# A change to a kernel

A Trainium2 kernel in raw Bass. Each change is traced through the code before it is run; then its result is given, and at the end why.

## The inputs

From the reference program:

~~~python
kernel_name = 'mk_decoder_postln_d2_seqx_r4_f9eee0'
~~~

The reference program's inputs, by name, type and shape:

~~~text
x: float32 [8, 256, 256]
ctx_1024: float32 [8, 256, 256]
_lenS2: int32 [8]
mask_Bx1x1xS2_if1: int32 [8, 1, 1, 256]
L0_attn_proj_q: float32 [8, 256, 128]
L0_attn_proj_k: float32 [256, 128]
L0_attn_proj_v: float32 [256, 128]
L0_attn_proj_o: float32 [8, 256, 128]
L0_xattn_W: float32 [256, 256]
L0_xattn_b: float32 [256]
L0_ffn_ln1_w: float32 [256]
L0_ffn_ln2_w: float32 [256]
L0_ffn_wq: float32 [256, 256]
L0_ffn_wk: float32 [256, 256]
L0_ffn_wv: float32 [256, 256]
L0_ffn_wo: float32 [256, 256]
L0_ffn_gate_w: float32 [8, 256]
L0_ffn_w1: float32 [8, 512, 256]
L0_ffn_w2: float32 [8, 256, 512]
L0_ffn_w3: float32 [8, 512, 256]
L1_attn_a: float32 [256]
L1_attn_b: float32 [256]
L1_attn_w_out: float32 [256, 256]
L1_attn_b_out: float32 [256]
L1_xattn_Wv: float32 [256, 256]
L1_xattn_bv: float32 [256]
L1_xattn_Wk: float32 [256, 256]
L1_xattn_bk: float32 [256]
L1_xattn_Wq: float32 [256, 256]
L1_xattn_bq: float32 [256]
L1_xattn_Wo: float32 [256, 256]
L1_xattn_bo: float32 [256]
L1_ffn_Wr: float32 [256, 8]
L1_ffn_br: float32 [8]
L1_ffn_W1: float32 [8, 256, 1024]
L1_ffn_b1: float32 [8, 1024]
L1_ffn_W2: float32 [8, 1024, 256]
L1_ffn_b2: float32 [8, 256]
~~~

## The kernel

This version passes the check below. Parts that the changes do not touch are left out, as marked.

~~~python
from contextlib import ExitStack
import concourse.bass as bass
from concourse import mybir
F32 = mybir.dt.float32
I32 = mybir.dt.int32
U32 = mybir.dt.uint32
ALU = mybir.AluOpType
ACT = mybir.ActivationFunctionType
AX = mybir.AxisListType
P = 128
B = 8
S = 256
D = 256
T2 = S // P
D2 = D // P
H0 = 8
HM = 16
HD = D // HM
E = 8
# ... lines 20 to 22 left out
FT1 = F1 // P
# ... lines 24 to 28 left out
NEG1 = -1e20
U_A = H0 + 1 + HM
U_C = HM
# ... lines 32 to 34 left out
def build(nc, A, out):
    with ExitStack() as ctx:
        def sb(name, shape, dt=F32):
            return ctx.enter_context(nc.sbuf_tensor("s_" + name, shape, dt))
        def sem(name):
            return ctx.enter_context(nc.semaphore(name))
# ... lines 41 to 43 left out
        bank = [ctx.enter_context(nc.psum_tensor(f"bank{i}", [P, 2, 256], F32)) for i in range(8)]
        sc_ps = bank[0:2]
        pt_ps = bank[2:4]
        W_BANK = (bank[4], bank[7])
        F_BANK = (bank[5], bank[6])
# ... lines 49 to 59 left out
        w3 = sb("w3", [P, E, D2, F0])
        w2 = sb("w2", [P, E, FT0, D])
        cw = wq0[:].rearrange("p a (c n) -> p (a c) n", n=D)
        wv1, wk1, wq1, wo1 = (cw[:, 2 * i:2 * i + 2, :] for i in range(4))
        wout = wx
        wr = sb("wr", [P, D2, E])
# ... lines 66 to 82 left out
        bout, bo1, bv1 = bx, ln2w, sb("bv1", [P, D])
        ah = sb("ah", [P, D2])
        av = sb("av", [P, D2])
        bvec = sb("bvec", [P, D2])
        bq1 = sb("bq1", [P, D2])
        bk1 = sb("bk1", [P, D2])
        bke = sb("bke", [P, D2])
        bko = sb("bko", [P, D2])
        br1 = sb("br1", [1, E])
# ... lines 92 to 95 left out
        cT = act_tile("cT")
# ... lines 97 to 100 left out
        probs = [act_tile(f"probs{i}") for i in range(3)]
# ... lines 102 to 105 left out
        xb = act_tile("xb")
# ... lines 107 to 110 left out
        QTm = act_tile("QTm")
        KTe = act_tile("KTe")
        KTo = act_tile("KTo")
        VmP = sb("VmP", [P, T2, D + HD])
        Vm = VmP[:, :, 0:D]
        On = act_tile("On")
        h = act_tile("h")
        n2 = act_tile("n2")
        nmax = sb("nmax", [P, 4, T2])
        rs0 = sb("rs0", [P, 3, T2])
        rr0 = sb("rr0", [P, 3, T2])
        rsm = sb("rsm", [P, T2, HM])
        rrm = sb("rrm", [P, T2, HM])
# ... lines 124 to 130 stand in the diff
        hF = wo0[:].rearrange("p h n -> p (h n)").rearrange("p (f n) -> p f n", n=S)
        mask_i = sb("mask_i", [P, S], I32)
        mask1 = sb("mask1", [P, S])
        class Norm:
# ... lines 135 to 141 left out
        nA, nC, nF = Norm("na"), Norm("nc"), Norm("nf")
# ... lines 143 to 188 left out
        msum = sb("msum", [P, D2])
        lr = sb("lr", [1, E])
        lmx = sb("lmx", [1, 8])
        lmi = sb("lmi", [1, 8], U32)
        x3, x3T, yT, x4, x4T, x5, x5T = x1, tT, nT, x2, xT, h, n2
        qF, kFe, kFo, vF = QTm, KTe, KTo, Vm
        rF, xF = wqm, wkm
# ... lines 196 to 200 left out
        consts = sem("consts")
# ... lines 202 to 204 left out
        cT_in = sem("cT_in")
        w_filled = [sem("w_filled0"), sem("w_filled1")]
        w_copied = [sem("w_copied0"), sem("w_copied1")]
        f_filled = [sem("f_filled0"), sem("f_filled1")]
        f_copied = [sem("f_copied0"), sem("f_copied1")]
        scores = sem("scores")
        smax = sem("smax")
# ... lines 212 to 214 left out
        turned = sem("turned")
# ... lines 216 to 246 left out
        y_out = [sem("y_out0"), sem("y_out1")]
        gi = sem("gi")
        yk_in = sem("yk_in")
# ... lines 250 to 261 stand in the diff
        pick_ok = sem("pick_ok")
        ex_in = sem("ex_in")
        f_r = sem("f_r")
        f_out = sem("f_out")
        out_done = sem("out_done")
        def need(eng, s, n):
            if isinstance(n, int) and n <= 0:
                return
            eng.wait_ge(s, n)
        def apart(eng):
            eng.nop(nofuse=True)
        class Work:
            def __init__(self, banks, filled, copied, per, base):
                self.banks, self.filled, self.copied, self.per, self.base = banks, filled, copied, per, base
            def ps(self, i):
                return self.banks[i % 2]
            def n(self, b, i):
                return b * self.per[i % 2] + (self.base[i % 2] + i // 2)
            def free(self, eng, b, i):
                need(eng, self.copied[i % 2], self.n(b, i))
            def full(self, eng, b, i):
                need(eng, self.filled[i % 2], self.n(b, i) + 1)
            def out(self, eng, b, i):
                need(eng, self.copied[i % 2], self.n(b, i) + 1)
            def fill(self, ins, i):
                ins.then_inc(self.filled[i % 2], 1)
            def copy(self, ins, i):
                ins.then_inc(self.copied[i % 2], 1)
        (CTXW, ATTN0, X1T, XATT, N1T, QM, KM, VM) = range(8, 16)
        HEADS0 = 16
        WA = Work(W_BANK, w_filled, w_copied, (12, 12), (0, 0))
        (OMT, PROJ, N2T, LOGIT, RANK) = range(5, 10)
        F_FIRST = Work(F_BANK, f_filled, f_copied, (5, 5), (0, 0))
        F_NEXT = Work(F_BANK, f_filled, f_copied, (5, 5), (-2, -3))
# ... lines 296 to 306 stand in the diff
        def _(sp):
            for t, name in ((wq0, "wq0"), (wk0, "wk0"), (wv0, "wv0")):
                sp.dma_start(t[:], A[name]).then_inc(w0_in, 16)
            sp.dma_start(xT[:], A["xT"][0]).then_inc(xT_in, 16)
            sp.dma_start(cT[:], A["cT"][0]).then_inc(cT_in, 16)
            sp.dma_start(x[:], A["x"][0]).then_inc(x_in, 16)
            sp.dma_start(lens_i[:], A["lens"].partition_broadcast(P)).then_inc(const_in, 16)
            sp.dma_start(bx[:], A["bx"].partition_broadcast(P)).then_inc(const_in, 16)
            sp.dma_start(ln2w[:], A["ln2w"].partition_broadcast(P)).then_inc(const_in, 16)
            sp.dma_start(bv1[:], A["bv1"].partition_broadcast(P)).then_inc(const_in, 16)
            for t, name in ((ln1w, "ln1w"), (av, "a"), (bvec, "b"), (bq1, "bq1"), (bk1, "bk1"), (br1, "br1"),
                            (wr, "wr")):
                sp.dma_start(t[:], A[name]).then_inc(const_in, 16)
            for t, name in ((wo0, "wo0"), (wx, "wx"), (wqm, "wqm"), (wkm, "wkm"), (wvm, "wvm"), (wom, "wom"),
                            (wg, "wg")):
                sp.dma_start(t[:], A[name]).then_inc(wA_in, 16)
            def residual_out(b):
                sp.wait_ge(hx_ok, b + 1)
                sp.dma_start(hx_d[bass.ds(b, 1)].rearrange("e p n -> p (e n)"),
                             xb[:].rearrange("p a b -> p (a b)")).then_inc(hx_out, 16)
            def loads(b, first, last):
                if not last:
                    FA(b).full(sp, b, 4)
                    sp.dma_start(xT[:], A["xT"][bass.ds(b + 1, 1)].rearrange("e p a n -> p (e a) n")).then_inc(xT_in, 16)
# ... lines 331 to 351 left out
            sp.dma_start(bo1[:], A["bo1"].partition_broadcast(P)).then_inc(wC_in, 16)
# ... lines 353 to 355 left out
            def slot_load(t, p, first):
# ... lines 357 to 361 left out
                sp.dma_start(xg[p], rows_d[bass.ds(row, P)]).then_inc(xg_in[p], 16)
            def slot_store(t, p):
                s = 2 * t + p
                sp.wait_ge(b_ys, s + 1)
                sp.dma_start(y_d[bass.ds(s * P, P)], yo[p]).then_inc(y_out[p], 16)
            for p in range(2):
                slot_load(0, p, True)
            with sp.Fori(0, SLOTS // 2 - 1) as t:
                for p in range(2):
                    slot_load(t + 1, p, False)
                    slot_store(t, p)
            for p in range(2):
                slot_store(SLOTS // 2 - 1, p)
# ... lines 375 to 394 stand in the diff
                sp.dma_start(W1s, A["W1"][bass.ds(e, 1)].rearrange("e p a n -> p (e a) n")).then_inc(ex_in, 16)
                sp.dma_start(W2s, A["W2"][bass.ds(e, 1)].rearrange("e p a n -> p (e a) n")).then_inc(ex_in, 16)
                sp.dma_start(b1s[:], A["b1"][bass.ds(e, 1)].rearrange("e p n -> p (e n)")).then_inc(ex_in, 16)
                sp.dma_start(b2s[:], A["b2"][bass.ds(e, 1)].rearrange("b n -> (b n)").partition_broadcast(P)).then_inc(ex_in, 16)
# ... lines 399 to 413 stand in the diff
        def _(g):
            g.memset(ident[:], 0.0).then_inc(cv, 1)
            g.memset(upper[:], 1.0).then_inc(cv, 1)
            g.memset(ones[:], 1.0).then_inc(consts, 1)
            g.memset(half[:], -0.5).then_inc(consts, 1)
            g.memset(run[:], 0.0).then_inc(consts, 1)
            g.wait_ge(cv, 2)
            g.affine_select(out=ident[:], in_=ident[:], compare_op=ALU.not_equal, fill=1.0, base=0,
                            pattern=[[-1, P]], channel_multiplier=1).then_inc(consts, 1)
            g.affine_select(out=upper[:], in_=upper[:], compare_op=ALU.is_gt, fill=0.0, base=0,
                            pattern=[[1, P]], channel_multiplier=-1).then_inc(consts, 1)
            big = dict(allow_small_or_imprecise_dtypes=True)
            g.iota(ki[:], [[1, S]], base=0, channel_multiplier=0, **big).then_inc(consts, 1)
            g.iota(qi[:], [[P, T2]], base=0, channel_multiplier=1, **big).then_inc(consts, 1)
            g.iota(ei[:], [[1, E]], base=0, channel_multiplier=0, **big).then_inc(consts, 1)
            g.iota(ebase[:], [[REG, E]], base=0, channel_multiplier=0, **big).then_inc(consts, 1)
            g.iota(thr[:], [[P, TOK // P]], base=0, channel_multiplier=0, **big).then_inc(consts, 1)
            g.iota(si[:], [[1, SLOTS]], base=0, channel_multiplier=0, **big).then_inc(consts, 1)
            g.iota(pidx[:], [[1, 1]], base=0, channel_multiplier=1, **big).then_inc(consts, 1)
# ... lines 433 to 435 left out
            def root(n, k):
                g.wait_ge(n.var, k)
                g.tensor_tensor(n.rstd[:], n.ve[:], half[:], ALU.pow).then_inc(n.root, 1)
            pc = sb("pc", [P, 1])
            qn = sb("qn", [P, T2])
            def end(b):
# ... lines 442 to 483 left out
            def gather(b):
                need(g, comb, b)
                need(g, yk_in, 64 * b)
                g.tensor_copy(gidx[:], yu_all[:, bass.ds(b, 1), :].rearrange("p b n -> p (b n)")).then_inc(gi, 1)
                g.wait_ge(gi, b + 1)
                apart(g)
                for t in range(T2):
                    for k in range(2):
# ... lines 492 to 513 stand in the diff
                need(g, f_out, b)
                for t in range(T2):
                    ins = g.tensor_tensor(rF[:, t, :], x5[:, t, :], b2s[:], ALU.add)
                ins.then_inc(f_r, 1)
                root(nF, b + 1)
            for p in range(2):
                g.wait_ge(y_out[p], 16 * (SLOTS // 2))
# ... lines 521 to 531 stand in the diff
                a.wait_ge(smax, nm)
                for t in range(T2):
                    ins = a.activation(dst[:, t, :], src[:, t, :], ACT.Exp, bias=bias[:, t:t + 1], scale=scale,
                                       accum_out=acc(t))
                ins.then_inc(expd, 1)
            def copy_f(b, i):
                FA(b).full(a, b, i)
                ps = FA(b).ps(i)
                if i > 0:
                    ins = a.activation(QT[:, 2 * i - 2:2 * i, :], ps[:], ACT.Copy)
                else:
# ... lines 543 to 554 stand in the diff
            def copy_w(W, b, i, dst):
                W.full(a, b, i)
                W.copy(a.activation(dst, W.ps(i)[:], ACT.Copy), i)
            for i in range(5):
                copy_f(0, i)
            def end(b, i):
# ... lines 561 to 567 left out
            def layer0(b, first, last):
                for i in range(H0 + 3):
                    if i < H0:
                        u = U_A * b + i
                        if i >= 3:
                            a.wait_ge(turned, u - 2)
# ... lines 574 to 592 left out
                for t in range(D2):
                    ins = a.activation(nT[:, t, :], WA.ps(N1T)[:, t, :], ACT.Copy, scale=ln1w[:, t:t + 1])
                WA.copy(ins, N1T)
                WA.full(a, b, QM)
                WA.copy(a.activation(QTm[:], WA.ps(QM)[:], ACT.Copy, scale=1.0 / SQM), QM)
# ... lines 598 to 610 stand in the diff
            layer0(0, True, False)
            with a.Fori(1, B - 1) as b:
                layer0(b, False, False)
# ... lines 614 to 617 left out
            a.activation(ah[:], av[:], ACT.Tanh).then_inc(consts, 1)
            def slot(s, p, first):
# ... lines 620 to 622 left out
                a.activation(xgT[p], bank[p][:, 0, :].rearrange("p (t n) -> p t n", t=2), ACT.Copy).then_inc(b_xs, 1)
# ... lines 624 to 627 left out
            def slot_out(s, p, first):
# ... lines 629 to 631 left out
                a.activation(hidT[p], bank[6][:].rearrange("p a (c n) -> p (a c) n", n=P), ACT.Copy).then_inc(b_ts, 1)
# ... lines 633 to 640 left out
            slots(1)
            with a.Fori(2, SLOTS // 2) as t:
# ... lines 643 to 689 stand in the diff
                return pe.matmul(o, l, rh, start=(k == 0), stop=(k == n - 1))
            def proj(b, i):
                FA(b).free(pe, b, i)
# ... lines 693 to 705 left out
            def turn(W, b, i, src):
                W.free(pe, b, i)
                for t in range(T2):
                    for d in range(D2):
                        ins = pe.transpose(W.ps(i)[:, d, t * P:(t + 1) * P], src[:, t, d * P:(d + 1) * P], ident[:])
                W.fill(ins, i)
            def lin(W, b, i, lT, rh, n=D):
                W.free(pe, b, i)
                for t in range(T2):
                    for d in range(D2):
                        ins = mm(W.ps(i)[:, t, 0:n], lT[:, d, t * P:(t + 1) * P], rh[:, d, :], d, D2)
                W.fill(ins, i)
            def linT(W, b, i, w, xt):
                W.free(pe, b, i)
                for o in range(D2):
                    for d in range(D2):
                        ins = mm(W.ps(i)[:, o, :], w[:, d, o * P:(o + 1) * P], xt[:, d, :], d, D2)
                W.fill(ins, i)
            def turn_probs(src, k, u, ringed):
                if ringed:
                    pe.wait_ge(turned_sb, u - 1)
                for t in range(T2):
# ... lines 728 to 734 stand in the diff
                            pe.wait_ge(expd if W is WA else smax, u_of(i) - 1)
                        j, p0 = i // 8, 32 * ((i % 8) // 2)
                        kk = (ke, ko)[i % 2]
                        for t in range(T2):
                            ins = mm(sc_ps[i % 2][:, t, :], q[p0:p0 + 32, j, t * P:(t + 1) * P], kk[p0:p0 + 32, j, :], 0, 1)
                        ins.then_inc(scores, 1)
                    if 2 <= i < HM + 2:
                        k = i - 2
                        pe.wait_ge(expd, u_of(k) + 1)
# ... lines 744 to 749 stand in the diff
                            for j in range(4):
                                k = 4 * g + j
                                ins = mm(W.ps(i0 + 2 * g)[32 * j:32 * j + 32, 0, :],
                                         VmP[:, m, k * HD:k * HD + 32], ring[k % len(ring)][:, m, :], m, T2)
                        W.fill(ins, i0 + 2 * g)
# ... lines 755 to 762 left out
            pe.wait_ge(consts, 12)
# ... lines 764 to 768 left out
            def end(b, i):
# ... lines 770 to 792 left out
            def layer0(b, first, last):
# ... lines 794 to 841 left out
                pe.wait_ge(expd, u(H0) + 1)
                turn_probs(probs[2], 0, 0, False)
                pe.wait_ge(turned_sb, u(H0) + 1)
# ... lines 845 to 848 left out
                linT(WA, b, QM, wqm, nT)
                linT(WA, b, KM, wkm, nT)
                lin(WA, b, VM, nT, wvm)
                WA.out(pe, b, KM)
                WA.out(pe, b, VM)
# ... lines 854 to 860 stand in the diff
            layer0(B - 1, False, True)
            for i in (0, 2, 6, 8):
                end(B, i)
# ... lines 864 to 912 left out
                slot_up(2 * t + 1, 1, False)
                slot_down(2 * t, 0, False)
# ... lines 915 to 975 stand in the diff
            v.wait_ge(consts, 12)
            idv = ident[:].rearrange("p (g two n) -> p g two n", two=2, n=HD)
            v.tensor_reduce(even[:], idv[:, :, 0, :], AX.XY, ALU.add).then_inc(consts, 1)
            v.tensor_reduce(odd[:], idv[:, :, 1, :], AX.XY, ALU.add).then_inc(consts, 1)
            v.wait_ge(consts, 14)
            v.wait_ge(const_in, 16 * 11)
            v.tensor_scalar(bke[:], bk1[:], even[:, 0:1], None, ALU.mult)
            v.tensor_scalar(bko[:], bk1[:], odd[:, 0:1], None, ALU.mult).then_inc(consts, 1)
            def finish_norm(n, k, src, dst, done, mean=True):
                v.wait_ge(n.root, k + 1)
                for t in range(T2):
                    if mean:
                        ins = v.tensor_scalar(dst[:, t, :], src[:, t, :], n.mv[:, t, 0:1], n.rstd[:, t:t + 1],
                                              ALU.subtract, ALU.mult)
                    else:
                        ins = v.tensor_scalar(dst[:, t, :], src[:, t, :], n.rstd[:, t:t + 1], None, ALU.mult)
                ins.then_inc(done, 1)
            def stats(n, k, ks, src):
                for t in range(T2):
                    ins = v.bn_stats(n.st[:, t, :], src[:, t, :])
                ins.then_inc(n.stats, 1)
                v.wait_ge(n.stats, k + 1)
                apart(v)
                for t in range(T2):
                    ins = v.bn_aggr(n.mv[:, t, :], n.st[:, t, :])
                ins.then_inc(n.mean, 1)
                v.wait_ge(n.mean, ks + 1)
                v.tensor_scalar(n.ve[:], n.mv[:, :, 1], EPS, None, ALU.add).then_inc(n.var, 1)
# ... lines 1004 to 1029 left out
            def head_out(W, b, i0, g, n, ue):
                v.wait_ge(expd, ue)
                hs = slice(4 * g, 4 * g + 4)
                v.reciprocal(rrm[:, :, hs], rsm[:, :, hs]).then_inc(inv_m, 1)
                v.wait_ge(inv_m, 4 * n + (g + 1))
                i = i0 + 2 * g + 1
                W.full(v, b, i)
                for t in range(T2):
                    ins = v.tensor_tensor(On[:, t, 64 * g:64 * g + 64].rearrange("p (h n) -> p h n", n=HD),
                                          W.ps(i)[:, t, 0:P].rearrange("p (h n) -> p h n", n=32)[:, :, 0:HD],
                                          rrm[:, t, hs].unsqueeze(2).broadcast_to([P, 4, HD]), ALU.mult)
                W.copy(ins, i)
# ... lines 1042 to 1213 left out
            v.tensor_reduce(yf[:], ymul[:].rearrange("p t k e -> p (t k) e"), AX.X, ALU.add).then_inc(route_pos, 1)
            v.wait_ge(route_pos, 3 * B + 3)
            link(v.tensor_copy(yu_all[:].rearrange("p b n -> p (b n)"), yf[:]))
            def slot(s, p, first):
# ... lines 1218 to 1220 left out
                v.tensor_tensor(hid[p], bank[3 + 2 * p][:].rearrange("p a b -> p (a b)"), gate[p], ALU.mult).then_inc(b_hid, 1)
# ... lines 1222 to 1233 left out
                slot(2 * t + 1, 1, False)
                slot_y(t, 0, False)
            slots(1)
# ... lines 1237 to 1255 stand in the diff
                v.wait_ge(comb1, 2 * b + 1)
                for t in range(T2):
                    ins = v.scalar_tensor_tensor(r[:, t, :], yk[0][:, t, :], pk[:, t, 0:1], x[:, t, :], ALU.mult, ALU.add)
                ins.then_inc(comb1, 1)
                v.wait_ge(comb1, 2 * b + 2)
                for t in range(T2):
# ... lines 1262 to 1314 stand in the diff
        return np.asarray(w).reshape(2, P, -1).transpose(1, 0, 2)
    def a(name):
        return np.asarray(inputs[name])
    def turned(x):
        return x.reshape(B, S, 2, P).transpose(0, 3, 2, 1)
# ... lines 1320 to 1344 left out
        "wout": tiled(a("L1_attn_w_out").T),
        "bout": a("L1_attn_b_out"),
        "wv1": tiled(a("L1_xattn_Wv")),
        "wk1": tiled(a("L1_xattn_Wk")),
        "wq1": tiled(a("L1_xattn_Wq")),
        "wo1": tiled(a("L1_xattn_Wo")),
# ... lines 1351 to 1354 left out
        "wr": tiled(a("L1_ffn_Wr")),
# ... lines 1356 to 1362 left out
def kernel(**inputs):
# ... lines 1364 to 1366 left out
    arrays, A = {}, {}
    for name, v in lay(inputs).items():
        arrays[f"in_{name}"] = v
        A[name] = nc.dram_tensor(f"in_{name}", v.shape, mybir.dt.from_np(v.dtype), kind="ExternalInput").ap()
# ... lines 1371 to 1374 left out
~~~

## The check

Each version is built for the chip and then run in the instruction-level simulator with its race detector on. The run must end, and the outputs must be finite and agree with the reference within bounds. A version can fail by a data race, a semaphore race, a deadlock, NaN or inf, wrong values, a read of memory that it has not written, or a refusal by the build. The simulator fills memory that was never written with NaN and refuses most reads of bytes that still belong to an earlier tile.

## Change 1, to the kernel above

~~~diff
--- before.py
+++ after.py
@@ -124,7 +124,10 @@
         W1s = QT[:].rearrange("p h n -> p (h n)").rearrange("p (t f) -> p t f", t=D2)
         ring0 = [probsT[i][:] for i in range(2)] + [OT[:, 2 * i:2 * i + 2, :] for i in range(4)]
         ring1 = [w1[:, i, :, 0:S] for i in range(6)]
-        OTq = r
+        OTq0, OTq1 = r, w3[:, 0, :, 0:S]
+        oT = w3[:, 1, :, 0:S]
+        r5 = w3[:, 2, :, 0:S]
+        x4b = w3[:, 3, :, 0:S]
         W2s = OT[:].rearrange("p h n -> p (h n)").rearrange("p (f d) -> p f d", d=D)
         b1s = sb("b1s", [P, FT1])
         b2s = sb("b2s", [P, D])
@@ -250,12 +253,12 @@
         hx_in = sem("hx_in")
         comb1 = sem("comb1")
         comb = sem("comb")
-        c_r = sem("c_r")
         x3_ok = sem("x3_ok")
         scan_ok = sem("scan_ok")
         x4_ok = sem("x4_ok")
         x5_ok = sem("x5_ok")
-        cb = sem("cb")
+        x3b_ok = sem("x3b_ok")
+        x4b_ok = sem("x4b_ok")
         mi_in = sem("mi_in")
         mask1_ok = sem("mask1_ok")
         rt1 = sem("rt1")
@@ -296,11 +299,19 @@
         F_LAST = Work(F_BANK, f_filled, f_copied, (5, 5), (-5, -5))
         def FA(b):
             return F_NEXT if not isinstance(b, int) or 0 < b < B else F_FIRST if b == 0 else F_LAST
-        (K1, V1, X3T, SSM, X4T, Q1) = range(6)
-        HEADS1 = 6
-        (O1T, PROJ1, X5T, ROUTE) = range(14, 18)
-        WC = Work(W_BANK, w_filled, w_copied, (9, 9), (12 * B, 12 * B))
-        FC = Work(F_BANK, f_filled, f_copied, (3, 2), (5 * B, 5 * B))
+        (O1T, PROJ1, X3T, SSM, X5T, ROUTE, X4T, UP, K1, Q1, DOWN, V1) = (0, 1, 2, 3, 4, 5, 6, 7, 11, 12, 13, 14)
+        HEADS1 = 0
+        WC = Work(W_BANK, w_filled, w_copied, (4, 4), (12 * B, 12 * B))
+        BEGIN = (X3T, SSM, X4T, K1, Q1, V1)
+        END = (O1T, PROJ1, X5T, ROUTE, UP, UP + 1, UP + 2, UP + 3, DOWN)
+        class Bodies(Work):
+            def n(self, b, i):
+                if not isinstance(b, int):
+                    return b * self.per[i % 2] + (self.n(1, i) - self.per[i % 2])
+                done = [(c, j) for c in range(-1, B + 1) for j in range(15)
+                        if (j in BEGIN and c + 1 < B) or (j in END and c - 1 >= 0)]
+                return self.base[i % 2] + sum(1 for u in done if u < (b, i) and u[1] % 2 == i % 2)
+        FC = Bodies(F_BANK, f_filled, f_copied, (8, 7), (5 * B, 5 * B))
         U0 = U_A * B
         block = ctx.enter_context(nc.Block())
         @block.sync
@@ -375,20 +386,17 @@
             for p in range(2):
                 sp.wait_ge(y_out[p], 16 * (SLOTS // 2))
             sp.wait_ge(hx_out, 16 * B)
-            def loads_c(b, first):
-                if not first:
-                    sp.wait_ge(comb, b)
-                    WC.full(sp, b - 1, V1)
+            def x_load(b):
                 sp.dma_start(x[:], hx_d[bass.ds(b, 1)].rearrange("e p n -> p (e n)")).then_inc(hx_in, 16)
+            def mask_load(b):
+                sp.dma_start(mask_i[:], A["mask"][bass.ds(b, 1)].rearrange("b n -> (b n)").partition_broadcast(P)).then_inc(mi_in, 16)
+            def cT_load(b):
                 sp.dma_start(cT[:], A["cT"][bass.ds(b, 1)].rearrange("e p a n -> p (e a) n")).then_inc(cT_in, 16)
-                if not first:
-                    sp.wait_ge(mask1_ok, b)
-                sp.dma_start(mask_i[:], A["mask"][bass.ds(b, 1)].rearrange("b n -> (b n)").partition_broadcast(P)).then_inc(mi_in, 16)
             def expert_load(b):
                 sp.wait_ge(pick_ok, b + 1)
                 if not isinstance(b, int) or b > 0:
-                    FC.full(sp, b - 1, 4)
-                    FC.out(sp, b - 1, 3)
+                    FC.full(sp, b, DOWN)
+                    FC.out(sp, b, UP + 3)
                     sp.wait_ge(f_r, b)
                 apart(sp)
                 e = sp.value_load(lmi[0:1, 0:1], min_val=0, max_val=E - 1)
@@ -399,15 +407,29 @@
             def store_c(b):
                 sp.wait_ge(f_out, b + 1)
                 sp.dma_start(out[bass.ds(b, 1)].rearrange("e (a p) n -> p (e a) n", p=P), xF[:]).then_inc(out_done, 16)
-            loads_c(0, True)
-            loads_c(1, False)
-            expert_load(0)
-            with sp.Fori(1, B - 1) as b:
-                loads_c(b + 1, False)
-                store_c(b - 1)
-                expert_load(b)
-            store_c(B - 2)
-            expert_load(B - 1)
+            def body(b, load, expert, store):
+                if load:
+                    sp.wait_ge(comb, b + 2)
+                    x_load(b + 2)
+                if store:
+                    store_c(b - 2)
+                if expert:
+                    expert_load(b - 1)
+                if load:
+                    sp.wait_ge(mask1_ok, b + 2)
+                    mask_load(b + 2)
+                    FC.full(sp, b, V1)
+                    cT_load(b + 2)
+            x_load(0)
+            cT_load(0)
+            mask_load(0)
+            body(-1, True, False, False)
+            body(0, True, False, False)
+            body(1, True, True, False)
+            with sp.Fori(2, B - 2) as b:
+                body(b, True, True, True)
+            for b in range(B - 2, B + 1):
+                body(b, False, True, True)
             store_c(B - 1)
             sp.wait_ge(out_done, 16 * B)
         @block.gpsimd
@@ -492,22 +514,26 @@
                         j = 2 * t + k
                         g.indirect_dma_start(yk[k][:, t, :], None, y_d,
                                              bass.IndirectOffsetOnAxis(ap=gidx[:, j:j + 1], axis=0)).then_inc(yk_in, 16)
-            def layer1(b, first, last):
-                root(nC, 3 * b + 1)
-                if not last:
-                    gather(b + 1)
-                g.wait_ge(x3_ok, b + 1)
-                for t in range(T2):
-                    ins = g.tensor_tensor(xb[:, t, :], x3[:, t, :], bout[:], ALU.add)
-                ins.then_inc(cb, 1)
-                root(nC, 3 * b + 2)
-                g.wait_ge(x4_ok, b + 1)
-                for t in range(T2):
-                    ins = g.tensor_tensor(xb[:, t, :], x4[:, t, :], bo1[:], ALU.add)
-                ins.then_inc(cb, 1)
-                if not first:
+            def body(b, begin, end, more):
+                if begin:
+                    root(nC, 2 * (b + 1) + 1)
+                    if more:
+                        gather(b + 2)
+                    g.wait_ge(x3_ok, b + 2)
+                    for t in range(T2):
+                        ins = g.tensor_tensor(xb[:, t, :], x3[:, t, :], bout[:], ALU.add)
+                    ins.then_inc(x3b_ok, 1)
+                if end:
+                    root(nA, b + 4 * B)
+                if not isinstance(b, int) or 0 <= b < B:
+                    g.wait_ge(x4_ok, b + 1)
+                    for t in range(T2):
+                        ins = g.tensor_tensor(x4b[:, t, :], x4[:, t, :], bo1[:], ALU.add)
+                    ins.then_inc(x4b_ok, 1)
+                if begin:
+                    root(nC, 2 * (b + 1) + 2)
+                if end:
                     ffn_part(b - 1)
-                root(nC, 3 * b + 3)
             def ffn_part(b):
                 g.wait_ge(ex_in, 64 * (b + 1))
                 g.wait_ge(x5_ok, b + 1)
@@ -521,11 +547,14 @@
             g.wait_ge(plan, 17)
             g.wait_ge(wC_in, 16 * 7)
             gather(0)
-            layer1(0, True, False)
-            with g.Fori(1, B - 1) as b:
-                layer1(b, False, False)
-            layer1(B - 1, False, True)
-            ffn_part(B - 1)
+            body(-1, True, False, True)
+            body(0, True, False, True)
+            body(1, True, True, True)
+            with g.Fori(2, B - 2) as b:
+                body(b, True, True, True)
+            body(B - 2, True, True, False)
+            body(B - 1, False, True, False)
+            body(B, False, True, False)
         @block.scalar
         def _(a):
             def exps(src, dst, bias, scale, acc, nm):
@@ -543,12 +572,12 @@
                     a.activation(KT[:], ps[:, 0, :], ACT.Copy)
                     ins = a.activation(V[:], ps[:, 1, :].rearrange("p (t n) -> p t n", t=2), ACT.Copy)
                 FA(b).copy(ins, i)
-            def four_heads(W, b, i0, k):
-                for g in range(HM // 4):
-                    if k == min(4 * g + 6, HM - 1):
-                        if g >= 2:
-                            W.full(a, b, i0 + 2 * g - 3)
-                        copy_half(W, b, i0 + 2 * g, OTq[:, g % 2, :])
+            def four_heads(W, b, i0, i, OTq):
+                if i >= 6 and i % 4 == 2:
+                    g = (i - 6) // 4
+                    if g >= 2:
+                        W.full(a, b, i0 + 2 * g - 3)
+                    copy_half(W, b, i0 + 2 * g, OTq[:, g % 2, :])
             def copy_half(W, b, i, dst):
                 W.full(a, b, i)
                 W.copy(a.activation(dst, W.ps(i)[:, 0, :], ACT.Copy), i)
@@ -598,13 +627,14 @@
                 WA.full(a, b, KM)
                 a.activation(KTe[:], WA.ps(KM)[:], ACT.Copy, scale=even[:, 0:1])
                 WA.copy(a.activation(KTo[:], WA.ps(KM)[:], ACT.Copy, scale=odd[:, 0:1]), KM)
-                for k in range(HM):
-                    u = U_A * b + H0 + 1 + k
-                    if k >= 3:
-                        a.wait_ge(turned, u - 2)
-                    exps(sc_ps[k % 2], probs[k % 3], nmax[:, k % 4], 1.0,
-                         lambda t: rsm[:, t, k:k + 1], u + 1)
-                    four_heads(WA, b, HEADS0, k)
+                for k in range(HM + 3):
+                    if k < HM:
+                        u = U_A * b + H0 + 1 + k
+                        if k >= 3:
+                            a.wait_ge(turned, u - 2)
+                        exps(sc_ps[k % 2], probs[k % 3], nmax[:, k % 4], 1.0,
+                             lambda t: rsm[:, t, k:k + 1], u + 1)
+                    four_heads(WA, b, HEADS0, k, OTq0)
                     if not last and k < 2:
                         copy_f(b + 1, 3 + k)
             a.wait_ge(consts, 14)
@@ -643,47 +673,62 @@
                 slots(t)
             slot_out(SLOTS - 1, 1, False)
             def ffn_up(b, i):
-                FC.full(a, b, i)
+                FC.full(a, b, UP + i)
                 if i == 0:
-                    a.wait_ge(ex_in, 64 * (b + 1))
+                    a.wait_ge(ex_in, 64 * b)
                 for j in range(2):
                     f = 2 * i + j
-                    ins = a.activation(hF[:, f, :], FC.ps(i)[:, j, :], ACT.Relu, bias=b1s[:, f:f + 1])
-                FC.copy(ins, i)
-            def layer1(b, first):
-                WC.full(a, b, K1)
+                    ins = a.activation(hF[:, f, :], FC.ps(UP + i)[:, j, :], ACT.Relu, bias=b1s[:, f:f + 1])
+                FC.copy(ins, UP + i)
+            def keys(b):
+                FC.full(a, b, K1)
                 for t in range(D2):
-                    a.activation(kFe[:, t, :], WC.ps(K1)[:, t, :], ACT.Identity, bias=bke[:, t:t + 1],
+                    a.activation(kFe[:, t, :], FC.ps(K1)[:, t, :], ACT.Identity, bias=bke[:, t:t + 1],
                                  scale=even[:, 0:1])
-                    ins = a.activation(kFo[:, t, :], WC.ps(K1)[:, t, :], ACT.Identity, bias=bko[:, t:t + 1],
+                    ins = a.activation(kFo[:, t, :], FC.ps(K1)[:, t, :], ACT.Identity, bias=bko[:, t:t + 1],
                                        scale=odd[:, 0:1])
-                WC.copy(ins, K1)
-                WC.full(a, b, X3T)
-                for t in range(D2):
-                    ins = a.activation(x3T[:, t, :], WC.ps(X3T)[:, t, :], ACT.Copy, scale=bvec[:, t:t + 1])
-                WC.copy(ins, X3T)
-                copy_w(WC, b, X4T, x4T[:])
-                WC.full(a, b, Q1)
-                for t in range(D2):
-                    ins = a.activation(qF[:, t, :], WC.ps(Q1)[:, t, :], ACT.Identity, bias=bq1[:, t:t + 1])
-                WC.copy(ins, Q1)
-                for k in range(HM):
-                    u = U_C * b + (U0 + k)
-                    exps(probs[k % 3], probs[k % 3], nmax[:, k % 4], -1.0, lambda t: rsm[:, t, k:k + 1], u + 1)
-                    four_heads(WC, b, HEADS1, k)
-                    if not first and k < 4:
-                        ffn_up(b - 1, k)
-                copy_w(WC, b, O1T, x3T[:])
-                WC.full(a, b, X5T)
-                for t in range(D2):
-                    ins = a.activation(x5T[:, t, :], WC.ps(X5T)[:, t, :], ACT.Copy, accum_out=msum[:, t:t + 1])
-                WC.copy(ins, X5T)
+                FC.copy(ins, K1)
+            def between(b, i, begin, end):
+                if end:
+                    if i == 0:
+                        copy_w(FC, b, O1T, oT)
+                    if i == 6:
+                        FC.full(a, b, X5T)
+                        for t in range(D2):
+                            ins = a.activation(x5T[:, t, :], FC.ps(X5T)[:, t, :], ACT.Copy, accum_out=msum[:, t:t + 1])
+                        FC.copy(ins, X5T)
+                    if 12 <= i < 16:
+                        ffn_up(b, i - 12)
+                if begin:
+                    if i == 3:
+                        FC.full(a, b, X3T)
+                        for t in range(D2):
+                            ins = a.activation(x3T[:, t, :], FC.ps(X3T)[:, t, :], ACT.Copy, scale=bvec[:, t:t + 1])
+                        FC.copy(ins, X3T)
+                    if i == 9:
+                        copy_w(FC, b, X4T, x4T[:])
+                    if i == 16:
+                        keys(b)
+                    if i == 17:
+                        FC.full(a, b, Q1)
+                        for t in range(D2):
+                            ins = a.activation(qF[:, t, :], FC.ps(Q1)[:, t, :], ACT.Identity, bias=bq1[:, t:t + 1])
+                        FC.copy(ins, Q1)
+            def body(b, begin, heads, end):
+                for i in range(HM + 3):
+                    if heads and i < HM:
+                        u = U_C * b + (U0 + i)
+                        exps(probs[i % 3], probs[i % 3], nmax[:, i % 4], -1.0, lambda t: rsm[:, t, i:i + 1], u + 1)
+                    if heads:
+                        four_heads(WC, b, HEADS1, i, OTq1)
+                    between(b, i, begin, end)
             a.wait_ge(consts, 16)
-            layer1(0, True)
-            with a.Fori(1, B) as b:
-                layer1(b, False)
-            for i in range(4):
-                ffn_up(B - 1, i)
+            body(-1, True, False, False)
+            body(0, True, True, False)
+            with a.Fori(1, B - 1) as b:
+                body(b, True, True, True)
+            body(B - 1, False, True, True)
+            body(B, False, False, True)
         @block.tensor
         def _(pe):
             def mm(o, l, rh, k, n):
@@ -728,7 +773,7 @@
                     for m in range(T2):
                         ins = pe.transpose(pt_ps[k % 2][:, m, t * P:(t + 1) * P], src[:, t, m * P:(m + 1) * P], ident[:])
                 ins.then_inc(turned, 1)
-            def heads(W, b, u_of, q, ke, ko, ring, i0, between):
+            def heads(W, b, u_of, q, ke, ko, ring, OTq, i0, between, values=None):
                 for i in range(HM + 5):
                     if i < HM:
                         if i >= 2:
@@ -744,6 +789,8 @@
                         turn_probs(probs[k % 3], k, u_of(k), k >= 2)
                     if i >= 6 and i % 4 == 2:
                         g = (i - 6) // 4
+                        if g == 0 and values:
+                            values()
                         pe.wait_ge(turned_sb, u_of(4 * g + 3) + 1)
                         W.free(pe, b, i0 + 2 * g)
                         for m in range(T2):
@@ -854,7 +901,7 @@
                 def between(i):
                     if not last and i < 2:
                         proj(b + 1, 3 + i)
-                heads(WA, b, lambda k: U_A * b + (H0 + 1 + k), QTm, KTe, KTo, ring0, HEADS0, between)
+                heads(WA, b, lambda k: U_A * b + (H0 + 1 + k), QTm, KTe, KTo, ring0, OTq0, HEADS0, between)
             layer0(0, True, False)
             with pe.Fori(1, B - 1) as b:
                 layer0(b, False, False)
@@ -915,61 +962,77 @@
             slot_t(SLOTS - 1, 1, False)
             slot_down(SLOTS - 1, 1, False)
             def ffn_up(b, i):
-                FC.free(pe, b, i)
+                FC.free(pe, b, UP + i)
                 for j in range(2):
                     f = 2 * i + j
                     for d in range(D2):
-                        ins = mm(FC.ps(i)[:, j, :], W1s[:, d, f * P:(f + 1) * P], x5T[:, d, :], d, D2)
-                FC.fill(ins, i)
+                        ins = mm(FC.ps(UP + i)[:, j, :], W1s[:, d, f * P:(f + 1) * P], x5T[:, d, :], d, D2)
+                FC.fill(ins, UP + i)
             def ffn_down(b):
-                FC.out(pe, b, 2)
-                FC.out(pe, b, 3)
+                FC.out(pe, b, UP + 2)
+                FC.out(pe, b, UP + 3)
+                FC.free(pe, b, DOWN)
                 for t in range(T2):
                     for f in range(FT1):
-                        ins = mm(FC.ps(4)[:, t, :], hF[:, f, t * P:(t + 1) * P], W2s[:, f, :], f, FT1)
-                FC.fill(ins, 4)
-            def layer1(b, first):
-                pe.wait_ge(cT_in, 16 * B + 16 * (b + 1))
-                linT(WC, b, K1, wk1, cT)
-                lin(WC, b, V1, cT, wv1)
-                pe.wait_ge(x3_ok, b + 1)
-                turn(WC, b, X3T, x3)
-                pe.wait_ge(scan_ok, b + 1)
-                lin(WC, b, SSM, yT, wout)
-                pe.wait_ge(x4_ok, b + 1)
-                turn(WC, b, X4T, x4)
-                WC.out(pe, b, X4T)
-                linT(WC, b, Q1, wq1, x4T)
-                WC.out(pe, b, Q1)
+                        ins = mm(FC.ps(DOWN)[:, t, :], hF[:, f, t * P:(t + 1) * P], W2s[:, f, :], f, FT1)
+                FC.fill(ins, DOWN)
+            def body(b, begin, with_heads, end):
                 def between(i):
-                    if first:
-                        return
-                    if i < 4:
+                    if end:
                         if i == 0:
+                            WC.out(pe, b - 1, HEADS1 + 7)
+                            turn(FC, b, O1T, On)
+                        if i == 2:
+                            FC.out(pe, b, O1T)
+                            lin(FC, b, PROJ1, oT, wo1)
+                        if i == 6:
+                            pe.wait_ge(x5_ok, b)
+                            turn(FC, b, X5T, x5)
+                        if i == 8:
+                            FC.out(pe, b, X5T)
+                            FC.free(pe, b, ROUTE)
+                            for d in range(D2):
+                                ins = mm(FC.ps(ROUTE)[0:1, 0, 0:E], msum[:, d:d + 1], wr[:, d, :], d, D2)
+                            FC.fill(ins, ROUTE)
+                        if i == 12:
                             pe.wait_ge(ex_in, 64 * b)
-                        ffn_up(b - 1, i)
-                    if i == HM:
-                        ffn_down(b - 1)
-                heads(WC, b, lambda k: U_C * b + (U0 + k), qF, kFe, kFo, ring1, HEADS1, between)
-                WC.out(pe, b, O1T - 1)
-                turn(WC, b, O1T, On)
-                WC.out(pe, b, O1T)
-                lin(WC, b, PROJ1, x3T, wo1)
-                pe.wait_ge(x5_ok, b + 1)
-                turn(WC, b, X5T, x5)
-                WC.out(pe, b, X5T)
-                WC.free(pe, b, ROUTE)
-                for d in range(D2):
-                    ins = mm(WC.ps(ROUTE)[0:1, 0, 0:E], msum[:, d:d + 1], wr[:, d, :], d, D2)
-                WC.fill(ins, ROUTE)
+                        if 12 <= i < 16:
+                            ffn_up(b, i - 12)
+                    if begin:
+                        if i == 3:
+                            pe.wait_ge(x3_ok, b + 2)
+                            turn(FC, b, X3T, x3)
+                        if i == 5:
+                            pe.wait_ge(scan_ok, b + 2)
+                            lin(FC, b, SSM, yT, wout)
+                        if i == 9:
+                            pe.wait_ge(x4_ok, b + 2)
+                            turn(FC, b, X4T, x4)
+                        if i == 16:
+                            pe.wait_ge(cT_in, 16 * B + 16 * (b + 2))
+                            linT(FC, b, K1, wk1, cT)
+                        if i == 17:
+                            FC.out(pe, b, X4T)
+                            linT(FC, b, Q1, wq1, x4T)
+                    if end and i == 19:
+                        ffn_down(b)
+                    if begin and i == 20:
+                        lin(FC, b, V1, cT, wv1)
+                if with_heads:
+                    FC.out(pe, b - 1, K1)
+                    FC.out(pe, b - 1, Q1)
+                    heads(WC, b, lambda k: U_C * b + (U0 + k), qF, kFe, kFo, ring1, OTq1, HEADS1, between,
+                          lambda: FC.out(pe, b - 1, V1))
+                else:
+                    for i in range(HM + 5):
+                        between(i)
             pe.wait_ge(wC_in, 16 * 7)
-            layer1(0, True)
-            with pe.Fori(1, B) as b:
-                layer1(b, False)
-            pe.wait_ge(ex_in, 64 * B)
-            for i in range(4):
-                ffn_up(B - 1, i)
-            ffn_down(B - 1)
+            body(-1, True, False, False)
+            body(0, True, True, False)
+            with pe.Fori(1, B - 1) as b:
+                body(b, True, True, True)
+            body(B - 1, False, True, True)
+            body(B, False, False, True)
         @block.vector
         def _(v):
             v.memset(VmP[:, :, D:D + HD], 0.0)
@@ -1237,19 +1300,7 @@
             with v.Fori(2, SLOTS // 2) as t:
                 slots(t)
             slot_y(SLOTS // 2 - 1, 1, False)
-            def ffn_end(b):
-                FC.full(v, b, 4)
-                v.wait_ge(f_r, b + 1)
-                FC.copy(v.tensor_tensor(rF[:], FC.ps(4)[:], rF[:], ALU.add), 4)
-                FC.out(v, b, 4)
-                stats(nF, b, b, rF)
-                need(v, out_done, 16 * b)
-                finish_norm(nF, b, rF, xF, f_out)
-            def layer1(b, first):
-                v.wait_ge(mi_in, 16 * (b + 1))
-                v.tensor_scalar(mask1[:], mask_i[:], 0.0, NEG1, ALU.is_equal, ALU.mult).then_inc(mask1_ok, 1)
-                WC.full(v, b, V1)
-                WC.copy(v.tensor_tensor(vF, WC.ps(V1)[:], bv1[:].unsqueeze(1).broadcast_to([P, 2, D]), ALU.add), V1)
+            def combine(b):
                 v.wait_ge(yk_in, 64 * (b + 1))
                 v.wait_ge(hx_in, 16 * (b + 1))
                 v.tensor_copy(pk[:].rearrange("p t k -> p (t k)"), pk_all[:, bass.ds(b, 1), :].rearrange("p b n -> p (b n)")).then_inc(comb1, 1)
@@ -1262,53 +1313,97 @@
                     ins = v.scalar_tensor_tensor(r[:, t, :], yk[1][:, t, :], pk[:, t, 1:2], r[:, t, :], ALU.mult, ALU.add)
                 ins.then_inc(comb, 1)
                 v.wait_ge(comb, b + 1)
-                stats(nC, 3 * b, 3 * b, r)
-                finish_norm(nC, 3 * b, r, x3, x3_ok)
-                v.wait_ge(consts, 16)
-                WC.out(v, b, X3T)
-                for t in range(D2):
-                    ins = v.tensor_tensor_scan(yT[:, t, :], ah[:, t:t + 1].broadcast_to([P, S]), x3T[:, t, :], 0.0,
-                                               ALU.mult, ALU.add)
-                ins.then_inc(scan_ok, 1)
-                WC.full(v, b, SSM)
-                v.wait_ge(cb, 2 * b + 1)
-                WC.copy(v.tensor_tensor(r[:], WC.ps(SSM)[:], xb[:], ALU.add), SSM)
-                WC.out(v, b, SSM)
-                stats(nC, 3 * b + 1, 3 * b + 1, r)
-                finish_norm(nC, 3 * b + 1, r, x4, x4_ok)
+                stats(nC, 2 * b, 2 * b, r)
+            def finish_expert(b):
+                need(v, out_done, 16 * b)
+                finish_norm(nF, b, rF, xF, f_out)
+            def mask_of(b):
+                v.wait_ge(smax, U_C * b + U0)
+                v.wait_ge(mi_in, 16 * (b + 1))
+                v.tensor_scalar(mask1[:], mask_i[:], 0.0, NEG1, ALU.is_equal, ALU.mult).then_inc(mask1_ok, 1)
+            def between(b, i, begin, end, out_before):
+                if i == 0:
+                    if begin:
+                        combine(b + 1)
+                    if out_before:
+                        finish_expert(b - 2)
+                if i == 1 and begin:
+                    finish_norm(nC, 2 * (b + 1), r, x3, x3_ok)
+                if i == 3 and end:
+                    v.wait_ge(x4b_ok, b)
+                    FC.full(v, b, PROJ1)
+                    FC.copy(v.tensor_tensor(r5, FC.ps(PROJ1)[:], x4b, ALU.add), PROJ1)
+                    FC.out(v, b, PROJ1)
+                    stats(nA, b + (4 * B - 1), b + (2 * B - 1), r5)
+                if i == 4 and end:
+                    need(v, f_r, b - 1)
+                    finish_norm(nA, b + (4 * B - 1), r5, x5, x5_ok)
+                if i == 4 and begin:
+                    FC.out(v, b, X3T)
+                    for t in range(D2):
+                        ins = v.tensor_tensor_scan(yT[:, t, :], ah[:, t:t + 1].broadcast_to([P, S]), x3T[:, t, :], 0.0,
+                                                   ALU.mult, ALU.add)
+                    ins.then_inc(scan_ok, 1)
+                if i == 6 and begin:
+                    FC.full(v, b, SSM)
+                    v.wait_ge(x3b_ok, b + 2)
+                    FC.copy(v.tensor_tensor(r[:], FC.ps(SSM)[:], xb[:], ALU.add), SSM)
+                    FC.out(v, b, SSM)
+                    stats(nC, 2 * (b + 1) + 1, 2 * (b + 1) + 1, r)
+                if i == 7 and begin:
+                    need(v, x4b_ok, b + 1)
+                    finish_norm(nC, 2 * (b + 1) + 1, r, x4, x4_ok)
+                if i == 9 and end:
+                    FC.full(v, b, ROUTE)
+                    FC.copy(v.scalar_tensor_tensor(lr[:], FC.ps(ROUTE)[0:1, 0, 0:E], 1.0 / S, br1[:], ALU.mult, ALU.add), ROUTE)
+                    FC.out(v, b, ROUTE)
+                    apart(v)
+                    v.max(lmx[:], lr[:]).then_inc(rt1, 1)
+                    v.wait_ge(rt1, b)
+                    apart(v)
+                    v.max_index(lmi[:], lmx[:], lr[:]).then_inc(pick_ok, 1)
+                if i == 16 and begin:
+                    mask_of(b + 1)
+            def last_steps(b, begin, end):
+                if end:
+                    FC.full(v, b, DOWN)
+                    v.wait_ge(f_r, b)
+                    FC.copy(v.tensor_tensor(rF[:], FC.ps(DOWN)[:], rF[:], ALU.add), DOWN)
+                if begin:
+                    FC.full(v, b, V1)
+                    FC.copy(v.tensor_tensor(vF, FC.ps(V1)[:], bv1[:].unsqueeze(1).broadcast_to([P, 2, D]), ALU.add), V1)
+                if end:
+                    FC.out(v, b, DOWN)
+                    stats(nF, b - 1, b - 1, rF)
+            def body(b, begin, heads, end, out_before):
+                if heads:
+                    v.wait_ge(mask1_ok, b + 1)
                 for i in range(HM + 2):
-                    if i < HM:
+                    if heads and i < HM:
                         uu = U_C * b + (U0 + i)
                         if i >= 3:
                             v.wait_ge(turned, uu - 2)
                         masked_max(uu, i, lambda t: mask1[:], 1.0 / SQM, sc_ps[i % 2], probs[i % 3])
-                    if i >= 2:
+                    if heads and i >= 2:
                         k = i - 2
                         copy_ring(WC, b, HEADS1, U_C * b + (U0 + k), k, ring1)
-                    if i >= 9 and i % 4 == 1:
+                    if heads and i >= 9 and i % 4 == 1:
                         g = (i - 9) // 4
                         head_out(WC, b, HEADS1, g, b + B, U_C * b + (U0 + 4 * g + 4))
-                head_out(WC, b, HEADS1, HM // 4 - 1, b + B, U_C * b + (U0 + HM))
-                if not first:
-                    ffn_end(b - 1)
-                v.wait_ge(cb, 2 * b + 2)
-                WC.full(v, b, PROJ1)
-                WC.copy(v.tensor_tensor(r[:], WC.ps(PROJ1)[:], xb[:], ALU.add), PROJ1)
-                WC.out(v, b, PROJ1)
-                stats(nC, 3 * b + 2, 3 * b + 2, r)
-                finish_norm(nC, 3 * b + 2, r, x5, x5_ok)
-                WC.full(v, b, ROUTE)
-                WC.copy(v.scalar_tensor_tensor(lr[:], WC.ps(ROUTE)[0:1, 0, 0:E], 1.0 / S, br1[:], ALU.mult, ALU.add), ROUTE)
-                WC.out(v, b, ROUTE)
-                apart(v)
-                v.max(lmx[:], lr[:]).then_inc(rt1, 1)
-                v.wait_ge(rt1, b + 1)
-                apart(v)
-                v.max_index(lmi[:], lmx[:], lr[:]).then_inc(pick_ok, 1)
-            layer1(0, True)
-            with v.Fori(1, B) as b:
-                layer1(b, False)
-            ffn_end(B - 1)
+                    between(b, i, begin, end, out_before)
+                if heads:
+                    head_out(WC, b, HEADS1, HM // 4 - 1, b + B, U_C * b + (U0 + HM))
+                last_steps(b, begin, end)
+            v.wait_ge(consts, 16)
+            body(-1, True, False, False, False)
+            body(0, True, True, False, False)
+            body(1, True, True, True, False)
+            body(2, True, True, True, True)
+            with v.Fori(3, B - 1) as b:
+                body(b, True, True, True, True)
+            body(B - 1, False, True, True, True)
+            body(B, False, False, True, True)
+            finish_expert(B - 1)
 def lay(inputs):
     import numpy as np
     def tiled(w):
~~~

### Trace

1. The diff, hunk by hunk.
 - Buffers: `OTq` splits into `OTq0 = r` and `OTq1`; `oT`, `r5`, `x4b` are also views of `w3` (experts 0 to 3).
 - Semaphores: `c_r` and `cb` go; `x3b_ok` and `x4b_ok` come.
 - Index map: FC (banks 5, 6) gets 15 indices and a counting class; WC (banks 4, 7) keeps only the 8 head fills.
 - Sync, GpSimd, Scalar, Tensor, Vector: layer 1 becomes bodies -1 to B. Body b ends item b-1, runs the heads of item b and begins item b+1.
 - Layer 0: `four_heads` runs in a 19-trip loop, so its last group comes at i=18 instead of k=15.

2. Buffers. The `w3` views are `[P, D2, S]`, the form `w1[:, i, :, 0:S]` already has for `ring1`; F0 is on a left-out line, so equal widths are read only from that pairing. The first writes are OTq1 by Scalar in body 0 and `x4b` by GpSimd after `x4_ok`. Both follow a Tensor fill issued after its expert matmuls, and Tensor completes matmuls in order, so the weights' last reads are over. Each view is written before its read: `oT` by `copy_w(FC, b, O1T, oT)`, `r5` by Vector's PROJ1 add.

3. FC counts. Even: 0,2,4,6,8,10,12,14 = 8. Odd: 1,3,5,7,9,11,13 = 7. This matches `(8, 7)`. Tensor's order is O1T(0), PROJ1(2), X3T(3), SSM(5), X5T(6), ROUTE(8), X4T(9), UP(12-15), K1(16), Q1(17), DOWN(19), V1(20), so indices 0 to 14 rise. BEGIN exists for c up to 6 and END from c=1, as in the calls.

4. Does the symbolic `n` hold for `b - 1` at the loop's first trip, b=1? It is `n(1,i) - per`. K1 (odd): bodies -1 and 0 give 2 each, body 1 before 11 gives 5, so n(1,11)=base+9 and the symbolic value for body 0 is base+2. The exact one is 2+1=base+3. So `FC.out(pe, b - 1, K1)` at b=1 waits for base+3, which is SSM's copy, one too few.

5. Is the key read then unordered? The next line is `FC.out(pe, b - 1, Q1)`: n(1,12)=base+8+6=14, minus 8 gives 6; exact is 4+2=6. It waits for 7, which is Scalar's Q1 copy. Scalar runs `keys(b)` at i=16 and Q1 at i=17, and the Trainium skill's PSUM page calls the ScalarE queue strict FIFO. The kernel reads completion the same way where KTe is written without an increment and KTo carries it. So the Q1 count carries K1's writes. V1: 8+7-8=7, exact 4+3=7. The short wait is harmless, and its semaphore only climbs through ordered copies.

6. Other symbolic arguments: sync uses `FC.full(sp, b, V1)` for b from 2 to 5, and `expert_load(b-1)` from 1. GpSimd has none. Vector starts at 3 and Scalar at 1. Bodies 7 and 8 use integers. All are exact.

7. WC: 4 and 4 per body, base 12B. `WC.out(pe, b - 1, HEADS1 + 7)` gives 4(b-1)+3+1 = 4b on the odd side, the last head_out of item b-1.

8. Can the mixed queues deadlock? Middle body. Vector i=0 `combine(b+1)` needs `yk_in` 64(b+2), from gather(b+1) in GpSimd body b-1, and `hx_in` from sync body b-1. Vector's i=1 `finish_norm` needs only GpSimd's root. GpSimd then meets `x3_ok` b+2 (Vector i=1), nA root (Vector i=3), `x4_ok` b+1 (earlier body), nC root (Vector i=6), then ffn. Tensor i=3 needs x3, i=5 needs the scan (Vector i=4), i=6 needs x5 (Vector i=4), i=9 needs x4 (Vector i=7). Vector i=4 needs scores 4, which Tensor issues before its i=5 wait. Vector i=9 needs ROUTE from Tensor i=8. No cycle.

9. The expert path: `pick_ok` reaches b at Vector i=9. Sync loads item b-1 after DOWN of body b-1 and `f_r` b-1. Tensor i=12 waits 64b. `ffn_part(b-1)` needs `f_out` b-1, from `finish_expert(b-2)` at Vector i=0. `last_steps` needs `f_r` b. The first output comes in body 2, where sync's `store_c(0)` is too. Last: bodies 6 to 8 store 4, 5, 6, then `store_c(7)` follows the final `finish_expert`. Counts end at 16B.

10. Loads: body -1 waits comb 1 and loads x 1; body 5 loads x 7. `mask_of(b+1)` at i=16 comes after all 16 maxima, `smax` at U_C(b+1)+U0. The cT reload follows V1's fill, the last reader of cT.

11. Overwrites across overlapped items.
 - qF, kFe, kFo: Tensor issues K1 at 16 and Q1 at 17, after scores at 15, and Scalar writes after those fills.
 - vF: V1 at 20, after the last value group at 18.
 - On: turned at i=0, rewritten at Vector i=9, after `FC.full(v, b, PROJ1)` at i=3.
 - x4: `need(v, x4b_ok, b + 1)` protects GpSimd's read.
 - x4b: rewritten after `root(nA, b + 4 * B)`, whose stats follow Vector's read of it.
 - x5: `need(v, f_r, b - 1)`. xb: Vector has read it before the next `x3_ok`.

12. Bank safety: for V1 to O1T, free waits for Vector's V1 copy; DOWN waits for K1's copy, V1 for Q1's. Every refill of banks 5 and 6 waits for the previous same-parity copy, whichever engine made it.

13. Norm counts. nC: items 2(b+1) and 2(b+1)+1 on both sides, from 0. nA at b=1 expects 4B earlier stats and variances and 2B means; layer 0's calls are left out, so this cannot be counted. GpSimd's `b + 4 * B` and Vector's k+1 agree.

14. `four_heads` at i=18: Tensor issues group 3 at its i=18, waiting for Vector's ring copy at i=17. Scalar's Q1 at 17 needs only Tensor 17. The wait on index 3 precedes reuse of the OTq half. Where `heads` calls `between` is left out; the old code relied on i=16 being reached.

15. New operands: the `x4b` add on GpSimd is SBUF only; PROJ1 and DOWN adds take one PSUM input each. Semaphore total is unchanged.

16. Weighing: the riskiest new access is Tensor's read of kFe/kFo in body 1 behind a K1 wait one too small; `FC.out(pe, b - 1, Q1)` closes it. What remains unseen is F0, nA's layer-0 count and the place of `between`. The forecast is a pass.

Verdict before the run: it passes the check (chance of passing: 80 in 100).

### Result

The version passed the check.

## Why change 1 passed

A near version failed with a data race:

~~~text
RaceCondition: Single-core race (core 0)
WRITE(s_mask1) without proper synchronization with prior op READ(s_mask1) which is DVE instruction #1421, but this WRITE is only synchronized with DVE instructions through #1418.
Prior Instruction I-5928 : DVE TENSOR_TENSOR_REDUCE_ADD_MIN out=[dt.float32@s_probs0_set+256:[[512, 128], [1, 256]], dt.float32@s_nmax_set+7:[[8, 128], [1, 1]]] in=[dt.float32@bank1_set+256:[[512, 128], [1, 256]], dt.float32@s_mask1_set:[[256, 128], [1, 256]], 300000000000000000000000000000000000000, -0.25] isa_opcode=174 verify=True op_name=TENSOR_TENSOR_REDUCE_ADD_MIN rd1_en=True subdim=0 shape=CustomDveShape.TTSS imm2=0.0 row=1 perf_max=0 stateful=False 
[cut]
~~~

From that version to this one:

~~~diff
--- before.py
+++ after.py
@@ -1319,4 +1319,5 @@
                 finish_norm(nF, b, rF, xF, f_out)
             def mask_of(b):
+                v.wait_ge(smax, U_C * b + U0)
                 v.wait_ge(mi_in, 16 * (b + 1))
                 v.tensor_scalar(mask1[:], mask_i[:], 0.0, NEG1, ALU.is_equal, ALU.mult).then_inc(mask1_ok, 1)
~~~

`mask1` is one buffer. The change moves its rewrite from the start of an item to trip i == 16 of the previous item's head loop, just after the sixteenth masked maximum reads it. Both instructions are on Vector.

The near version lacks only `v.wait_ge(smax, U_C * b + U0)`. Its message names the prior reader: `bank1`, `s_probs0`, `s_nmax+7`. That is head 15 (15 % 2 = 1, 15 % 3 = 0, slot 15 % 4 = 3, t = 1, so 3·2 + 1 = 7), the last maximum before the write. The write was synchronized only through #1418, short of #1421. The rule, from the message, is that program order on Vector does not order this write after the read; here the added semaphore wait does. The Trainium skill measures a same-engine read-after-write hazard on Vector, but not this write-after-read.

With argument b+1 the wait asks for U_C·(b+1) + U0, the count after all 16 maxima of item b. In body -1 it asks for U0, layer 0's total.

In the passing kernel the rewrite opened `layer1(b, first)`, after waits on later Vector work of the previous item, such as `WC.out(v, b, ROUTE)` and `v.wait_ge(rt1, b + 1)`. In the new one, `v.wait_ge(mask1_ok, b + 1)` orders the next reads after the write.

On a chip. No chip run of this version is shown, and a pass in the simulator leaves that open.

The trace in hindsight. The forecast was right. Step 10 reached the deciding place and gave the right count, "`smax` at U_C(b+1)+U0". It did not say that Vector program order alone would fail, and step 16 named the K1 wait as the riskiest instead. The recount of steps 4 and 5 holds: K1 gives 9 − 7 = 2 against an exact 3; Q1 gives 14 − 8 = 6 and V1 15 − 8 = 7, both exact. The pass settles, for the simulator, the short K1 wait, the nA counts of step 13 and the place of `between` in step 14. Steps 2 (F0), 13 and 14 rested on left-out lines.

To carry over. When a software-pipelining change moves the rewrite of a single buffer next to its last reader on the Vector engine, check that a semaphore wait covers that last reader's completion, with the count worked out for the shifted item.
